# A change to a kernel

A Trainium2 kernel in raw Bass. Each change is traced through the code before it is run; then its result is given, and at the end why.

## The inputs

From the reference program:

~~~python
kernel_name = 'mk_metaformer_d1_conv_nchw1024_d4a4d3'
~~~

The reference program's inputs, by name, type and shape:

~~~text
x: float32 [1, 1024, 64, 64]
L0_conv_log_A: float32 [64]
L0_conv_dt_w: float32 [1, 64]
L0_conv_dt_b: float32 [1]
L0_conv_ln_w: float32 [64, 64]
L0_conv_ln_b: float32 [64, 64]
L0_ffn_in_proj_w: float32 [4096, 1024]
L0_ffn_conv1d_w: float32 [2048, 1, 4]
L0_ffn_conv1d_bias: float32 [2048]
L0_ffn_x_proj_w: float32 [96, 2048]
L0_ffn_dt_proj_w: float32 [2048, 64]
L0_ffn_dt_proj_bias: float32 [2048]
L0_ffn_A_log: float32 [2048, 16]
L0_ffn_D: float32 [2048]
L0_ffn_conv1d_b_w: float32 [2048, 1, 4]
L0_ffn_conv1d_b_bias: float32 [2048]
L0_ffn_x_proj_b_w: float32 [96, 2048]
L0_ffn_dt_proj_b_w: float32 [2048, 64]
L0_ffn_dt_proj_b_bias: float32 [2048]
L0_ffn_A_b_log: float32 [2048, 16]
L0_ffn_D_b: float32 [2048]
L0_ffn_out_proj_w: float32 [1024, 2048]
~~~

## The kernel

This version passes the check below. Parts that the changes do not touch are left out, as marked.

~~~python
from contextlib import ExitStack
import concourse.bass as bass
from concourse import mybir
F32 = mybir.dt.float32
ALU = mybir.AluOpType
ACT = mybir.ActivationFunctionType
P = 128
C = 1024
HW = 4096
ROW = 64
NT = HW // P
KT = C // P
DI = 2048
DB = DI // P
NS = 16
R = 64
XO = R + 2 * NS
T = 512
NCH = HW // T
TB = T // P
TAPS = 4
HALO = TAPS - 1
G = 4
NG = NS // G
NOUT = 6
PN = [0, 3, 6, 9]
VN = [n for n in range(NS) if n not in PN]
NV, NP = len(VN), len(PN)
NW = 4
# ... lines 30 to 48 left out
    def sb(self, name, shape):
        return self.stack.enter_context(self.nc.sbuf_tensor(f"{self.stage}_{name}", shape, F32))
# ... lines 51 to 57 left out
def stage_channel_norm(nc, passed, xn, ident, mean_w, mean_ps, x_d):
    NX = 3
    FULL, LEFT = NT // NX, NT % NX
    with Scope(nc, "n1") as sc:
        xin = sc.sb("xin", [P, NX, KT, P])
# ... lines 63 to 75 left out
        def _(pool):
            nc.gpsimd.memset(ident[:], 0.0).then_inc(const_ready, 1)
            pool.wait_ge(const_ready, 1)
            nc.gpsimd.affine_select(out=ident[:], in_=ident[:], compare_op=ALU.not_equal, fill=1.0, base=0,
# ... lines 80 to 95 left out
        def _(pe):
# ... lines 97 to 99 left out
            def transpose(j, i):
                pe.wait_ge(x_loaded[i], (j + 1) * LOAD)
                pe.wait_ge(normalised, j * NX + i + 1)
                for k in range(KT):
                    last = nc.tensor.matmul(xt[:, i, k * P:(k + 1) * P], xin[:, i, k], ident[:], is_transpose=True,
                                            start=(k % 4 == 0), stop=(k % 4 == 3))
                last.then_inc(transposed, 1)
# ... lines 107 to 122 left out
        def _(dve):
            def statistics(j, i):
                dve.wait_ge(transposed, j * NX + i + 1)
                for h in range(2):
                    last = nc.vector.bn_stats(stats[:, i, h], xt[:, i, h * 512:(h + 1) * 512])
                last.then_inc(chain, 1)
# ... lines 129 to 158 left out
def stage_pixel_variance(nc, xn, mean_w, mean_ps, rstd2):
    with Scope(nc, "n2") as sc:
# ... lines 161 to 189 left out
        def _(pe):
# ... lines 191 to 194 left out
            with pe.Fori(0, NT // 2) as j:
                for s in range(2):
                    pe.wait_ge(squared, j * 2 + s + 1)
                    for h in range(2):
                        last = nc.tensor.matmul(var_ps[:, h * 512:(h + 1) * 512], mean_w[:],
                                                sq[:, s, h * 512:(h + 1) * 512], start=False, stop=False)
                    last.then_inc(summed, 1)
            for h in range(2):
                last = nc.tensor.matmul(var_ps[:, h * 512:(h + 1) * 512], zero[:, 0:P], zero[:], start=False, stop=True)
            last.then_inc(var_done, 1)
def stage_channel_scan(nc, passed, xn, ident, rstd2, mv, x_d, lnw_d, lnb_d, dtw_d, dtb_d, loga_d):
    with Scope(nc, "n3") as sc:
        lnw, lnb, aneg = sc.sb("lnw", [P, NT]), sc.sb("lnb", [P, NT]), sc.sb("aneg", [P, NT])
        dtw, dtb, row_w = sc.sb("dtw", [P, 1]), sc.sb("dtb", [P, 1]), sc.sb("row_w", [P, P])
        xin = sc.sb("xin", [P, 2, KT, P])
# ... lines 210 to 219 left out
        sp_done, decay_done, scan_done = sc.sem("sp_done"), sc.sem("decay_done"), sc.sem("scan_done")
# ... lines 221 to 240 left out
        def _(dve):
# ... lines 242 to 266 left out
            def scan(j):
                for s in range(2):
                    dve.wait_ge(decay_done, j * 2 + s + 3)
                    dve.wait_ge(added, j * 2 + s + 1)
                    nc.vector.tensor_tensor_scan(scanned[:, s], decay[:, s], xn[:, ds(j * (2 * C) + s * C, C)], 0.0,
                                                 ALU.mult, ALU.add).then_inc(scan_done, 1)
                for s in range(2):
                    dve.wait_ge(scan_done, j * 2 + s + 3)
# ... lines 275 to 277 left out
                for s in range(2):
                    hold(dve, added, j * 2 + s + 3, passed)
                    for h in range(2):
                        last = nc.vector.bn_stats(stats[:, s, h], xn[:, ds(j * (2 * C) + s * C + h * 512, 512)])
                    last.then_inc(chain, 1)
# ... lines 283 to 302 left out
        def _(act):
# ... lines 304 to 309 left out
            act.sem_inc(scan_done, 2)
            with act.Fori(0, NT // 2) as j:
                for s in range(2):
                    act.wait_ge(relu_done, j * 2 + s + 1)
                    nc.scalar.activation(mag[:, s], dt_ps[:, s], ACT.Abs, bias=dtb[:]).then_inc(ab_done, 1)
# ... lines 315 to 317 left out
                for s in range(2):
                    act.wait_ge(ab_done, j * 4 + s + 3)
                    nc.scalar.activation(mag[:, s], mag[:, s], ACT.Ln, bias=1.0).then_inc(log_done, 1)
                for s in range(2):
                    act.wait_ge(par_loaded, 5 * LOAD)
                    act.wait_ge(sp_done, j * 2 + s + 1)
                    act.wait_ge(scan_done, j * 2 + s + 1)
# ... lines 325 to 327 left out
        def _(pe):
            def dt_rows(j, ahead):
                for s in range(2):
# ... lines 331 to 333 left out
                    for h in range(2):
                        last = nc.tensor.matmul(dt_ps[:, s, h * 512:(h + 1) * 512], row_w[:],
                                                xn[:, ds(j * (2 * C) + s * C + h * 512, 512)], start=True, stop=True)
                    last.then_inc(dt_done, 1)
            def transpose(j):
                for s in range(2):
                    pe.wait_ge(x_loaded[s], (j + 1) * LOAD)
                    pe.wait_ge(added, j * 2 + s + 1)
                    for k in range(KT):
                        last = nc.tensor.matmul(xt[:, s, k * P:(k + 1) * P], xin[:, s, k], ident[:], is_transpose=True,
                                                start=(k % 4 == 0), stop=(k % 4 == 3))
                    last.then_inc(transposed, 1)
# ... lines 346 to 351 left out
def stage_token_norm(nc, xn, ident, mv, hnT_d, x1T_d, x_pad_d):
    with Scope(nc, "n4") as sc:
# ... lines 354 to 356 left out
        zero = sc.sb("zero", [P, DB * NS])
# ... lines 358 to 390 left out
        def _(act):
# ... lines 392 to 394 left out
            with act.Fori(0, NT // 2) as j:
                for s in range(2):
                    act.wait_ge(stats_ready, 1)
                    act.wait_ge(hn_t, j * 2 + s + 1)
                    nc.scalar.activation(hn[:, s], xn[:, ds(j * (2 * C) + s * C, C)], ACT.Identity,
                                         bias=nmr[:, ds(j * 2 + s, 1)],
# ... lines 401 to 406 left out
        def _(pe):
            pe.sem_inc(hn_t, 2)
            pe.sem_inc(x_t, 2)
            with pe.Fori(0, NT // 2) as j:
                for s in range(2):
                    pe.wait_ge(x_moved, j * 2 + s + 1)
                    pe.wait_ge(x_copied, j * 2 + s + 1)
                    for k in range(KT):
                        last = nc.tensor.matmul(x_ps[:, s, k * P:(k + 1) * P], xs[:, s, k * P:(k + 1) * P], ident[:],
                                                is_transpose=True, start=(k % 4 == 0), stop=(k % 4 == 3))
                    last.then_inc(x_t, 1)
                    pe.wait_ge(normed, j * 2 + s + 1)
                    pe.wait_ge(hn_copied, j * 2 + s + 1)
                    for k in range(KT):
                        last = nc.tensor.matmul(hn_ps[:, s, k * P:(k + 1) * P], hn[:, s, k * P:(k + 1) * P], ident[:],
                                                is_transpose=True, start=(k % 4 == 0), stop=(k % 4 == 3))
                    last.then_inc(hn_t, 1)
# ... lines 424 to 428 left out
            sp.wait_ge(zero_ready, 1)
            for side in (0, HALO + HW):
                sp.dma_start(x_pad_d[:, side:side + HALO].rearrange("(b p) t -> p b t", p=P),
                             zero[:, 0:DB * HALO].rearrange("p (b t) -> p b t", t=HALO)).then_inc(zero_stored, LOAD)
            with sp.Fori(0, NT // 2) as j:
                for s in range(2):
                    sp.wait_ge(x_copied, j * 2 + s + 3)
                    sp.dma_start(x1_v[:, :, ds(j * (2 * P) + s * P, P)],
                                 x_out[:, s].rearrange("p (k t) -> p k t", t=P)).then_inc(x_stored[s], LOAD)
                    sp.wait_ge(hn_copied, j * 2 + s + 3)
                    sp.dma_start(hn_v[:, :, ds(j * (2 * P) + s * P, P)],
                                 hn_out[:, s].rearrange("p (k t) -> p k t", t=P)).then_inc(hn_stored[s], LOAD)
            sp.wait_ge(zero_stored, 2 * LOAD)
            for s in range(2):
                sp.wait_ge(x_stored[s], (NT // 2 + 1) * LOAD)
                sp.wait_ge(hn_stored[s], (NT // 2 + 1) * LOAD)
def stage_scan(nc, rev, ident, hnT_d, win_d, wx_d, wdt_d, convp_d, par_d, skip_d,
               x_pad_d, xc_d, z_d, bc_d, yT_d):
    name = "bwd" if rev else "fwd"
    first = rev
    with Scope(nc, name) as sc:
        hn = sc.sb("hn", [P, KT, T])
        win = sc.sb("win", [P, 2, KT, P])
        diag = sc.sb("diag", [P, 2, TAPS, P])
        wx = sc.sb("wx", [P, 2, XO])
        convp = sc.sb("convp", [P, 2, TAPS + 1])
        x = sc.sb("x", [P, 2, T + HALO])
        xc_out = sc.sb("xc_out", [P, 2, T])
        z_out = sc.sb("z_out", [P, 2, T])
        zero = sc.sb("zero", [P, T])
        proj = sc.sb("proj", [XO, T])
        bcast_b, bcast_c = sc.sb("bcast_b", [P, NS, T]), sc.sb("bcast_c", [P, NS, T])
        par, skip = sc.sb("par", [P, 2, 1 + NS]), sc.sb("skip", [P, 2, 1])
        wdt = sc.sb("wdt", [R, 2, P])
# ... lines 463 to 469 stand in the diff
        hc = sc.sb("hc", [P, NOUT, T])
        hs, hp = sc.sb("hs", [P, NP, T]), sc.sb("hp", [P, NP, T])
        y_out = sc.sb("y_out", [P, 2, TB, P])
        da = sc.ps("da", [P, 3, T])
        h = sc.ps("h", [P, 2, T])
        yT = sc.ps("yT", [P, TB, P])
        proj_ps = sc.ps("proj_ps", [P, T])
        misc = sc.ps("misc", [P, T])
        names = ("setup", "hn_loaded", "diag_done", "in_mm", "in_copied", "conv_mm", "xc_copied", "proj_mm",
                 "proj_closed", "proj_copied", "bc_stored", "dt_mm", "dt_read", "v_done", "abs_exp", "ln_done",
                 "aneg_step", "pre_step", "du_done", "ud_done", "exp_done", "w_done", "scan_done", "hc_done", "h_saved",
                 "hc_used", "hp_done", "hp_used", "yT_copied", "stored", "passed")
        S = {n: sc.sem(n) for n in names}
        b_loaded, c_loaded = [sc.sem(f"b_loaded{g}") for g in range(NG)], [sc.sem(f"c_loaded{g}") for g in range(NG)]
        a_in, p_in, b_in, win_in = ([sc.sem(f"{n}{s}") for s in range(2)] for n in ("a_in", "p_in", "b_in", "win_in"))
        NA = 3
        NPL = 3
        NB = 1
        SCR = 4 * NW - 3
        def t0(k):
            return (NCH - 1) * T - k * T if rev else k * T
        def col(k):
            return t0(k) + HALO
        def flip(ap):
            return ap[:, ::-1] if rev else ap
        last_col = 0 if rev else T - 1
        def h_slot(n):
            if n in PN:
                return hs[:, PN.index(n)]
            return h[:, VN.index(n) % 2]
        def state_at(j, s, end, n):
            if end and s == 1:
                return state[:, n:n + 1]
            return state[:, ds(j * (2 * NS) + (s + 1) * NS + n, 1)]
        def state_before(j, s, n):
            return state[:, ds(j * (2 * NS) + s * NS + n, 1)]
        x_at = 0 if rev else HALO
        tap_at = [HALO - k if rev else k for k in range(TAPS)]
        def chunks(eng, pair, between, prologue):
            prologue()
            with eng.Fori(0, DB // 2) as j:
                pair(eng, j, j, a=True, b=False)
            between()
            with eng.Fori(0, NCH - 1) as k:
                with eng.Fori(0, DB // 2 - 1) as j:
                    pair(eng, k * (DB // 2) + j, j, a=True, b=True, k=k)
                pair(eng, k * (DB // 2) + DB // 2 - 1, DB // 2 - 1, a=True, b=True, k=k, end=True)
            with eng.Fori(0, DB // 2 - 1) as j:
                pair(eng, (NCH - 1) * (DB // 2) + j, j, a=False, b=True, k=NCH - 1)
            pair(eng, NCH * (DB // 2) - 1, DB // 2 - 1, a=False, b=True, k=NCH - 1, end=True)
# ... lines 520 to 527 stand in the diff
        all_stores = base[False, True] + DB * stores[False, True]
        block = sc.block()
        @block.sync
        def _(sp):
            def load_win(s, db):
                sp.dma_start(win[:, s], win_d[ds(db, 1)].rearrange("o p k d -> (o p) k d")).then_inc(win_in[s], LOAD)
            def load_hn(k):
                sp.dma_start(hn[:], hnT_d.rearrange("(k p) t -> p k t", p=P)[:, :, ds(t0(k), T)]
                             ).then_inc(S["hn_loaded"], LOAD)
            def load_a(s, db, k, with_win=True):
                if first and with_win:
                    load_win(s, db)
                if first:
                    halo = x[:, s, T:T + HALO]
                    sp.dma_start(halo, x_pad_d[ds(db * P, P), ds(col(k) + T, HALO)]).then_inc(a_in[s], LOAD)
                else:
                    sp.dma_start(x[:, s], x_pad_d[ds(db * P, P), ds(t0(k), T + HALO)]).then_inc(a_in[s], LOAD)
                sp.dma_start(wx[:, s], wx_d[ds(db, 1)].rearrange("o p k -> (o p) k")).then_inc(a_in[s], LOAD)
                sp.dma_start(convp[:, s], convp_d[ds(db, 1)].rearrange("o p k -> (o p) k")).then_inc(a_in[s], LOAD)
            def load_p(s, u_, db):
                sp.dma_start(wdt[:, s], wdt_d[ds(db, 1)].rearrange("o p k -> (o p) k")).then_inc(p_in[s], LOAD)
                sp.dma_start(par[:, s], par_d[ds(db, 1)].rearrange("o p k -> (o p) k")).then_inc(p_in[s], LOAD)
                sp.dma_start(xc[:, s], xc_d[ds(u_, 1)].rearrange("o p k -> (o p) k")).then_inc(p_in[s], LOAD)
            def load_b(s, u_, db):
                sp.dma_start(skip[:, s], skip_d[ds(db, 1)].rearrange("o p k -> (o p) k")).then_inc(b_in[s], LOAD)
                if not first:
                    load_win(s, db)
            def broadcast(k, ub=None, hn_chunk=None):
                hold(sp, S["proj_copied"], k + 1, S["passed"])
                sp.dma_start(bc_d[ds(k, 1)].rearrange("o n t -> (o n) t"), proj[R:XO, :]).then_inc(S["bc_stored"], LOAD)
                hold(sp, S["bc_stored"], k * LOAD + LOAD, S["passed"])
                for c, g in ((0, 0), (0, 1), (1, 0), (0, 2), (1, 1), (0, 3), (1, 2), (1, 3)):
                    if hn_chunk is not None and (c, g) == (0, 2):
                        load_hn(hn_chunk)
                    if ub is not None and c == 0:
                        hold(sp, S["w_done"], ub * NS + g * G + G, S["passed"])
                    elif ub is not None:
                        in_v, in_p = (sum(n < (g + 1) * G for n in ns) for ns in (VN, PN))
                        hold(sp, S["hc_done"], ub * NV + in_v + 2, S["passed"])
                        hold(sp, S["hp_done"], ub * NP + in_p + NP, S["passed"])
                    dst, sem = ((bcast_b, b_loaded), (bcast_c, c_loaded))[c]
                    src = bc_d[ds(k, 1)][:, c * NS + g * G:c * NS + (g + 1) * G].rearrange("o n t -> (o n) t")
                    sp.dma_start(dst[:, g * G:(g + 1) * G], src.partition_broadcast(P)).then_inc(sem[g], LOAD)
            def pair(eng, m, j, a, b, k=None, end=False, more=True):
# ... lines 572 to 575 left out
                for s in range(2):
                    if not b and first and not end:
                        hold(sp, S["in_mm"], ma * 2 + s + 1, S["passed"])
                        load_win(s, j * 2 + s + 2)
                for s in range(2):
                    db = j * 2 + s
                    ua, ub = ma * 2 + s, m * 2 + s
                    db2 = s if end else db + 2
                    nxt2 = b and (a or not end)
# ... lines 585 to 596 left out
                    if a and b and end and s == 0 and (more or not first):
# ... lines 598 to 603 left out
                    if a and b and end and s == 1:
# ... lines 605 to 613 left out
                    if b:
                        hold(sp, S["exp_done"], ub * NS + (2 * NS + 1), S["passed"])
                        hold(sp, S["ud_done"], ub + 3, S["passed"])
                    if nxt2 and a and (more or not end):
                        load_a(s, db2, ka + 1 if end else ka)
# ... lines 619 to 636 left out
            pair(sp, DB // 2 - 1, DB // 2 - 1, a=True, b=False, end=True)
            between()
            with sp.Fori(0, NCH - 2) as k:
                with sp.Fori(0, DB // 2 - 1) as j:
                    pair(sp, k * (DB // 2) + j, j, a=True, b=True, k=k)
                pair(sp, k * (DB // 2) + DB // 2 - 1, DB // 2 - 1, a=True, b=True, k=k, end=True)
            for k, a in ((NCH - 2, True), (NCH - 1, False)):
                with sp.Fori(0, DB // 2 - 1) as j:
                    pair(sp, k * (DB // 2) + j, j, a=a, b=True, k=k)
                pair(sp, (k + 1) * (DB // 2) - 1, DB // 2 - 1, a=a, b=True, k=k, end=True, more=False)
# ... lines 647 to 650 left out
        def _(pe):
            def dt_matmul(s, loads):
                pe.wait_ge(p_in[s], loads)
                nc.tensor.matmul(misc[:], wdt[:, s], proj[0:R, :], start=True, stop=True).then_inc(S["dt_mm"], 1)
            def in_proj(s, ma, m, chunk_loads, i0, i1, bank=misc[:]):
                if i0 == 0:
                    pe.wait_ge(win_in[s], (ma + 1 if first else m + 1) * LOAD)
                    pe.wait_ge(S["hn_loaded"], chunk_loads)
                for i in range(i0, i1):
                    last = nc.tensor.matmul(bank, win[:, s, i], hn[:, i], start=(i == 0), stop=(i == KT - 1))
                if i1 == KT:
                    last.then_inc(S["in_mm"], 1)
            def convolution(s, ma, bank=misc[:]):
# ... lines 664 to 668 left out
                for i in range(TAPS):
                    last = nc.tensor.matmul(bank, diag[:, s, i], x[:, s, tap_at[i]:tap_at[i] + T], start=(i == 0),
                                            stop=(i == TAPS - 1))
                last.then_inc(S["conv_mm"], 1)
# ... lines 673 to 678 left out
            def close_projection():
                nc.tensor.matmul(proj_ps[0:XO, :], zero[:, 0:XO], zero[:], start=False,
                                 stop=True).then_inc(S["proj_closed"], 1)
            def pair(eng, m, j, a, b, k=None, end=False):
                ma = a_pair(m, b)
                if not b:
                    for s in range(2):
                        if first:
                            pe.wait_ge(S["in_copied"], ma * 2 + s + 1)
                            in_proj(s, ma, m, LOAD, 0, KT, bank=h[:, s])
                    for s in range(2):
                        pe.wait_ge(S["xc_copied"], ma * 2 + s + 1)
                        convolution(s, ma, bank=da[:, s])
                    for s in range(2):
                        projection(s, ma)
                    return
                for s in range(2):
                    ua, ub = ma * 2 + s, m * 2 + s
                    nxt = a or not (end and s == 1)
                    late = a and end and s == 1
                    hn_loads = (k + 2 if first else k + 1) * LOAD
                    with_in = a or not first
                    own_in = with_in and not (end and s == 1)
                    ahead_in = with_in and end and s == 0
                    for n in range(NS):
                        if nxt and n == (LATE if late else 0):
                            pe.wait_ge(S["dt_read"], ub + 1)
                            if late:
                                pe.wait_ge(S["proj_copied"], k + 2)
                                pe.wait_ge(S["xc_copied"], ua + 3)
                            elif a:
                                pe.wait_ge(S["xc_copied"], ua + 2)
                            elif not first:
                                pe.wait_ge(S["in_copied"], ub + 2)
# ... lines 713 to 722 stand in the diff
                            in_proj(1, ma, m, hn_loads, 2 * (n - IN2), 2 * (n - IN2) + 2)
                        if a and n == (0 if late else 13 if end else CONV):
                            pe.wait_ge(S["in_copied"], (ua if first else ub) + (4 if end and s == 0 else 3))
                            if late:
                                pe.wait_ge(S["xc_copied"], ua + 2)
                            convolution(s, ma)
                        if a and not end and n == PROJ:
                            projection(s, ma)
                        if late and n == 4:
# ... lines 732 to 742 stand in the diff
                            if i == 0:
                                pe.wait_ge(S["yT_copied"], ub + 1)
# ... lines 745 to 760 stand in the diff
                dt_matmul(0, NPL * LOAD)
                open_projection()
            def prologue():
                pe.sem_inc(S["hc_used"], NOUT)
                pe.sem_inc(S["hp_used"], NP)
                pe.sem_inc(S["conv_mm"], 2)
                pe.wait_ge(S["setup"], 3)
                open_projection()
            chunks(pe, pair, between, prologue)
            close_projection()
        @block.scalar
# ... lines 772 to 778 stand in the diff
                    nc.scalar.activation(mag[:], v[:], ACT.Abs, bias=par[:, s, 0:1]).then_inc(S["abs_exp"], 1)
                    nc.scalar.activation(v[:], v[:], ACT.Relu, bias=par[:, s, 0:1]).then_inc(S["abs_exp"], 1)
                elif step == 1:
                    nc.scalar.activation(aneg[:, s], par[:, s, 1:1 + NS], ACT.Exp).then_inc(S["aneg_step"], 1)
                    act.wait_ge(S["abs_exp"], b_p1 * 3 - 1)
                    nc.scalar.activation(mag[:], mag[:], ACT.Exp, scale=-1.0).then_inc(S["abs_exp"], 1)
                    act.wait_ge(S["aneg_step"], b_p1 * 2 - 1)
                    nc.scalar.mul(aneg[:, s], aneg[:, s], -1.0).then_inc(S["aneg_step"], 1)
                elif step == 2:
                    act.wait_ge(S["abs_exp"], b_p1 * 3)
                    nc.scalar.activation(mag[:], mag[:], ACT.Ln, bias=1.0).then_inc(S["ln_done"], 1)
            def in_copy(s, ma, m, bank=misc[:]):
                act.wait_ge(S["in_mm"], (ma if first else m) * 2 + s + 1)
                if first:
                    act.wait_ge(a_in[s], (ma + 1) * (NA * LOAD))
                    out = x[:, s, x_at:x_at + T]
                else:
                    act.wait_ge(b_in[s], (m + 1) * (NB * LOAD))
                    out = z_out[:, s]
                nc.scalar.activation(out, bank, ACT.Copy).then_inc(S["in_copied"], 1)
            def xc_copy(s, ma, bank=misc[:]):
                act.wait_ge(a_in[s], (ma + 1) * (NA * LOAD))
                act.wait_ge(S["conv_mm"], ma * 2 + s + 3)
                nc.scalar.activation(xc_out[:, s], bank, ACT.Identity,
                                     bias=convp[:, s, TAPS:TAPS + 1]).then_inc(S["xc_copied"], 1)
            def proj_copy(chunk):
# ... lines 805 to 811 stand in the diff
                act.wait_ge(S["conv_mm"], ma * 2 + s + 1)
                for i in range(TAPS):
                    nc.scalar.activation(diag[:, s, i], ident[:], ACT.Copy,
                                         scale=convp[:, s, i:i + 1]).then_inc(S["diag_done"], 1)
            def save(j, s, end, n):
                if n < 3:
                    nc.scalar.activation(state_before(j, s, NS - 3 + n), h_slot(NS - 3 + n)[:, last_col:last_col + 1],
                                         ACT.Copy).then_inc(S["h_saved"], 1)
                else:
                    nc.scalar.activation(state_at(j, s, end, n - 3), h_slot(n - 3)[:, last_col:last_col + 1],
                                         ACT.Copy).then_inc(S["h_saved"], 1)
            def pair(eng, m, j, a, b, k=None, end=False):
                ma = a_pair(m, b)
                if not b:
                    for s in range(2):
                        diagonal(s, ma)
                        if first:
                            in_copy(s, ma, m, h[:, s])
                    for s in range(2):
                        xc_copy(s, ma, da[:, s])
                    return
                for s in range(2):
                    nxt = a or not (end and s == 1)
                    late = a and end and s == 1
                    with_in = a or not first
                    read_at, ln_steps = (9, (11, 12, 13)) if late else (4, (6, 7, 8))
                    for n in range(NS):
                        act.wait_ge(S["scan_done"], m * 32 + (s * 16 + n - (1 if s == 0 and n < 2 else 2) + SCR))
                        save(j, s, end, n)
                        if n == 0:
                            act.wait_ge(S["pre_step"], m * 4 + s * 2 + 2)
                            act.wait_ge(S["aneg_step"], m * 4 + s * 2 + 2)
                            act.wait_ge(b_in[s], (m + 1) * (NB * LOAD))
                        nc.scalar.activation(da[:, (s * NS + n) % 3], delta[:, s], ACT.Exp,
                                             scale=aneg[:, s, n:n + 1]).then_inc(S["exp_done"], 1)
                        if n == 3:
                            yT_copy(1 - s, m * 2 + s)
                        if n == 10:
                            nc.scalar.activation(ud[:, s], u[:, s], ACT.Copy,
                                                 scale=skip[:, s]).then_inc(S["ud_done"], 1)
                        if nxt and n == read_at:
                            act.wait_ge(p_in[1 - s], (m + s) * (NPL * LOAD) + NPL * LOAD)
                            dt_read(1 - s, m * 2 + s + 2)
                        if nxt and n in ln_steps:
                            softplus_tail(1 - s, m * 2 + s + 2, ln_steps.index(n))
                        if a and n == 5 and not late:
# ... lines 858 to 868 stand in the diff
                        if late and n == 5:
                            xc_copy(1, ma)
                        if late and n == 7:
                            proj_copy(k + 1)
            def between():
                proj_copy(0)
                act.wait_ge(p_in[0], NPL * LOAD)
                act.wait_ge(S["setup"], 4)
                dt_read(0, 1)
                for step in range(3):
                    softplus_tail(0, 1, step)
            def prologue():
                act.sem_inc(S["in_copied"], 2)
                act.sem_inc(S["xc_copied"], 2)
                act.sem_inc(S["exp_done"], NS + 1)
                act.sem_inc(S["ud_done"], 2)
                act.wait_ge(S["setup"], 3)
            chunks(act, pair, between, prologue)
            act.wait_ge(S["stored"], all_stores * LOAD)
            yT_copy(1, NCH * DB)
        @block.gpsimd
# ... lines 890 to 896 stand in the diff
                nc.gpsimd.tensor_scalar(u[:, s], xc[:, s], 10.0, -10.0, ALU.min, ALU.max).then_inc(S["pre_step"], 1)
                pool.wait_ge(S["ln_done"], b + 1)
                pool.wait_ge(S["abs_exp"], b * 3 + 3)
                pool.wait_ge(S["exp_done"], b * NS + 1)
                nc.gpsimd.tensor_tensor(delta[:, s], v[:], mag[:], ALU.add).then_inc(S["pre_step"], 1)
                pool.wait_ge(S["pre_step"], b * 2 + 2)
                nc.gpsimd.tensor_tensor(du[:, s], delta[:, s], u[:, s], ALU.mult).then_inc(S["du_done"], 1)
            def weigh_b(s, b, g, chunk, single=False):
                pool.wait_ge(S["du_done"], b + 1)
                pool.wait_ge(b_loaded[g], chunk * LOAD + LOAD)
                pool.wait_ge(S["scan_done"], b * NS + (g * G + G - NW * G + SCR))
                if single:
                    for i in range(G):
                        nc.gpsimd.tensor_tensor(w[:, g, i], du[:, s], bcast_b[:, g * G + i],
                                                ALU.mult).then_inc(S["w_done"], 1)
                else:
                    nc.gpsimd.tensor_tensor(w[:, g], du[:, s].unsqueeze(1).to_broadcast([P, G, T]),
                                            bcast_b[:, g * G:(g + 1) * G], ALU.mult).then_inc(S["w_done"], G)
            def weigh_c(b, i, chunk):
                n = PN[i]
                pool.wait_ge(c_loaded[n // G], chunk * LOAD + LOAD)
                pool.wait_ge(S["scan_done"], b * NS + (n + 1 + SCR))
                pool.wait_ge(S["hp_used"], b * NP + i + 1)
                nc.gpsimd.tensor_tensor(hp[:, i], hs[:, i], bcast_c[:, n], ALU.mult).then_inc(S["hp_done"], 1)
            def pair(eng, m, j, a, b, k=None, end=False):
                if not b:
                    return
                for s in range(2):
                    ub = m * 2 + s
                    nxt = a or not (end and s == 1)
                    late = a and end and s == 1
                    k2 = k + 1 if late else k
                    p_loads = (m + s) * (NPL * LOAD) + NPL * LOAD
                    weigh_b(s, ub, 2, k)
                    if nxt and not late:
# ... lines 932 to 951 left out
            def prologue():
                pool.sem_inc(S["hp_done"], NP)
                nc.gpsimd.memset(zero[:], 0.0).then_inc(S["setup"], 1)
                nc.gpsimd.memset(state[:], 0.0).then_inc(S["setup"], 1)
            chunks(pool, pair, between, prologue)
        @block.vector
        def _(dve):
            def slot_free(b, n):
                if n in PN:
                    dve.wait_ge(S["hp_done"], b * NP + (PN.index(n) + 1))
                else:
                    dve.wait_ge(S["hc_done"], b * NV + VN.index(n) + 1)
            def pair(eng, m, j, a, b, k=None, end=False):
                ma = a_pair(m, b)
                for s in range(2):
                    if not b:
                        continue
                    def scan(n):
                        p = s * NS + n
                        dve.wait_ge(S["exp_done"], m * 32 + (p + 1 + NS + 1))
                        if n < G or n % G == 0:
                            dve.wait_ge(S["w_done"], m * 32 + (s * 16 + (n + 1 if n < G else n + G)))
                        slot_free(m * 2 + s, n)
                        nc.vector.tensor_tensor_scan(flip(h_slot(n)), flip(da[:, p % 3]),
                                                     flip(w[:, n // G, n % G]),
                                                     state_at(j, s, end, n), ALU.mult,
                                                     ALU.add).then_inc(S["scan_done"], 1)
                    def weigh(n):
                        p, i = s * NS + n, s * NV + VN.index(n)
                        dve.wait_ge(c_loaded[n // G], k * LOAD + LOAD)
                        dve.wait_ge(S["scan_done"], m * 32 + p + 1 + SCR)
                        dve.wait_ge(S["hc_used"], m * (2 * NV) + i + 1)
                        if a or not end or s == 0 or n < NS - 3:
                            dve.wait_ge(S["h_saved"], m * (2 * NS) + (s * NS + n + 4))
                        nc.vector.tensor_tensor(hc[:, i % NOUT], h_slot(n), bcast_c[:, n],
# ... lines 987 to 995 stand in the diff
                nc.vector.memset(h[:], 0.0).then_inc(S["setup"], 1)
            def prologue():
                dve.sem_inc(S["scan_done"], SCR)
                dve.sem_inc(S["hc_done"], 2)
                nc.vector.memset(yT[:], 0.0).then_inc(S["setup"], 1)
            chunks(dve, pair, between, prologue)
def stage_out(nc, passed, ident, yf_d, yb_d, z_d, wout_d, x1T_d, out_d):
    with Scope(nc, "out") as sc:
        wout = sc.sb("wout", [P, KT, DB, P])
        yg = sc.sb("yg", [P, 2, DB, T])
        yf, yb = sc.sb("yf", [P, 2, T]), sc.sb("yb", [P, 2, T])
        z, sz = sc.sb("z", [P, 2, T]), sc.sb("sz", [P, 2, T])
        x1 = sc.sb("x1", [P, 2, T])
        o, test = sc.sb("o", [P, 2, T]), sc.sb("test", [P, 2, T])
        zero, one, minus = sc.sb("zero", [P, T]), sc.sb("one", [P, T]), sc.sb("minus", [P, T])
        yt_ps, o_ps = sc.ps("yt_ps", [P, 2, T]), sc.ps("o_ps", [P, 2, T])
        w_loaded, const_ready = sc.sem("w_loaded"), sc.sem("const_ready")
        y_loaded, x_loaded = [sc.sem(f"y_loaded{s}") for s in range(2)], [sc.sem(f"x_loaded{s}") for s in range(2)]
        o_stored = [sc.sem(f"o_stored{s}") for s in range(2)]
        summed, silu_done, yt_done, gated = sc.sem("summed"), sc.sem("silu_done"), sc.sem("yt_done"), sc.sem("gated")
        o_mm, o_read, o_step, o_done = sc.sem("o_mm"), sc.sem("o_read"), sc.sem("o_step"), sc.sem("o_done")
        STEPS = 6
        block = sc.block()
        def chunks(eng, prepare, project, ahead=0):
            def step(c, g, q):
                q2 = q + ahead
                if q2 < KT:
                    prepare(c + 1, 1 - g, q2)
                elif not (isinstance(c, int) and c + 2 == NCH):
                    prepare(c + 2, g, q2 - KT)
                project(c, g, q)
            for q in range(KT):
                prepare(0, 0, q)
            for q in range(ahead):
                prepare(1, 1, q)
            with eng.Fori(0, NCH // 2 - 1) as i:
                for g in range(2):
                    for q in range(KT):
                        step(i * 2 + g, g, q)
            for q in range(KT):
                step(NCH - 2, 0, q)
            for q in range(KT):
                project(NCH - 1, 1, q)
        @block.sync
        def _(sp):
# ... lines 1041 to 1053 left out
            def project(c, g, q):
                s = q % 2
                hold(sp, o_done, c * KT + q + 1, passed)
                sp.dma_start(x1[:, s], x1T_d[q * P:(q + 1) * P, ds(c * T, T)]).then_inc(x_loaded[s], LOAD)
                hold(sp, o_done, c * KT + q + 3, passed)
                sp.dma_start(out_d[q * P:(q + 1) * P, ds(c * T, T)], o[:, s]).then_inc(o_stored[s], LOAD)
            chunks(sp, prepare, project, ahead=1)
            for s in range(2):
                sp.wait_ge(o_stored[s], (NCH * KT // 2 + 1) * LOAD)
        @block.gpsimd
        def _(pool):
# ... lines 1065 to 1067 left out
            def prepare(c, g, q):
                for s in range(2):
                    pool.wait_ge(y_loaded[s], c * (KT * 3 * LOAD) + (q + 1) * 3 * LOAD)
# ... lines 1071 to 1073 left out
        def _(act):
            def prepare(c, g, q):
                for s in range(2):
                    act.wait_ge(y_loaded[s], c * (KT * 3 * LOAD) + (q + 1) * 3 * LOAD)
# ... lines 1078 to 1080 left out
        def _(pe):
            def prepare(c, g, q):
                for s in range(2):
# ... lines 1084 to 1086 left out
                    for tb in range(TB):
                        last = nc.tensor.matmul(yt_ps[:, s, tb * P:(tb + 1) * P], yf[:, s, tb * P:(tb + 1) * P],
                                                ident[:], is_transpose=True, start=(tb == 0), stop=(tb == TB - 1))
                    last.then_inc(yt_done, 1)
            def project(c, g, q):
                if q == 0:
                    pe.wait_ge(w_loaded, KT * LOAD)
                    pe.wait_ge(gated, c * DB + DB + 2)
                pe.wait_ge(o_read, c * KT + q + 1)
                for b in range(DB):
                    last = nc.tensor.matmul(o_ps[:, q % 2], wout[:, q, b], yg[:, g, b], start=(b == 0),
                                            stop=(b == DB - 1))
                last.then_inc(o_mm, 1)
            chunks(pe, prepare, project)
        @block.vector
        def _(dve):
# ... lines 1103 to 1112 left out
            def project(c, g, q):
                s = q % 2
                def after(step):
                    hold(dve, o_step, c * (KT * STEPS) + (q * STEPS + step), passed)
                dve.wait_ge(const_ready, 3)
                dve.wait_ge(o_mm, c * KT + q + 1)
                dve.wait_ge(o_stored[s], c * (KT // 2 * LOAD) + (q // 2 + 1) * LOAD)
                nc.vector.tensor_copy(o[:, s], o_ps[:, s]).then_inc(o_read, 1)
                dve.wait_ge(o_read, c * KT + q + 3)
# ... lines 1122 to 1124 left out
                for step, (op, bound, value) in ((2, (ALU.is_gt, FMAX, one)), (4, (ALU.is_lt, -FMAX, minus))):
                    dve.wait_ge(o_step, c * (KT * STEPS) + (q * STEPS + step))
# ... lines 1127 to 1129 left out
                dve.wait_ge(o_step, c * (KT * STEPS) + (q * STEPS + STEPS))
                dve.wait_ge(x_loaded[s], c * (KT // 2 * LOAD) + (q // 2 + 1) * LOAD)
                nc.vector.tensor_tensor(o[:, s], o[:, s], x1[:, s], ALU.add).then_inc(o_done, 1)
            chunks(dve, prepare, project)
def metaformer(nc, x, dt_w, dt_b, log_a, ln_w, ln_b, winx, winz, wout, wx, wdt, convp, par, skip, out):
# ... lines 1135 to 1139 left out
    bc = scratch("bc", (NCH, 2 * NS, T))
    yT = [scratch(f"yT{d}", (NCH * DB + 1, P, TB, P)) for d in range(2)]
    with Scope(nc, "all") as top:
        ident = top.sb("ident", [P, P])
        passed = top.sem("passed")
        with Scope(nc, "norm") as sc:
# ... lines 1146 to 1149 left out
            with Scope(nc, "mean") as ms:
                mean_ps = ms.ps("mean_ps", [P, C])
                stage_channel_norm(nc, passed, xn, ident, mean_w, mean_ps, x)
                stage_pixel_variance(nc, xn, mean_w, mean_ps, rstd2)
            stage_channel_scan(nc, passed, xn, ident, rstd2, mv, x, ln_w, ln_b, dt_w, dt_b, log_a)
            stage_token_norm(nc, xn, ident, mv, hnT, x1T, x_pad)
        for rev in (True, False):
            d = int(rev)
            stage_scan(nc, rev, ident, hnT, winx if rev else winz, wx[d], wdt[d], convp[d], par[d], skip[d], x_pad, xc, z, bc,
                       yT[d])
        stage_out(nc, passed, ident, yT[0], yT[1], z, wout, x1T, out)
def kernel(**inputs):
# ... lines 1162 to 1170 left out
    arrays = {
# ... lines 1172 to 1179 left out
        "wout": tiles(g["L0_ffn_out_proj_w"], KT),
    }
    for d, b in enumerate(("", "b_")):
        arrays[f"wx{d}"] = g[f"L0_ffn_x_proj_{b}w"].T.reshape(DB, P, XO)
        arrays[f"wdt{d}"] = g[f"L0_ffn_dt_proj_{b}w"].reshape(DB, P, R).transpose(0, 2, 1)
        arrays[f"convp{d}"] = per_block(g[f"L0_ffn_conv1d_{b}w"], g[f"L0_ffn_conv1d_{b}bias"])
        arrays[f"par{d}"] = per_block(g[f"L0_ffn_dt_proj_{b}bias"], g["L0_ffn_A_b_log" if d else "L0_ffn_A_log"])
# ... lines 1187 to 1191 left out
    both = {n: [ap[f"{n}0"], ap[f"{n}1"]] for n in ("wx", "wdt", "convp", "par", "skip")}
    metaformer(nc, ap["x"], ap["dt_w"], ap["dt_b"], ap["log_a"], ap["ln_w"], ap["ln_b"], ap["winx"], ap["winz"],
               ap["wout"], both["wx"], both["wdt"], both["convp"], both["par"], both["skip"], out)
    r = run_bass_kernel_spmd(nc, [arrays], core_ids=[0])
    return r.results[0]["out"].reshape(1, C, 64, 64)
~~~

## The check

Each version is built for the chip and then run in the instruction-level simulator with its race detector on. The run must end, and the outputs must be finite and agree with the reference within bounds. A version can fail by a data race, a semaphore race, a deadlock, NaN or inf, wrong values, a read of memory that it has not written, or a refusal by the build. The simulator fills memory that was never written with NaN and refuses most reads of bytes that still belong to an earlier tile.

## Change 1, to the kernel above

~~~diff
--- before.py
+++ after.py
@@ -463,7 +463,7 @@
         xc = sc.sb("xc", [P, 2, T])
         state = sc.sb("state", [P, DB * NS])
         aneg = sc.sb("aneg", [P, 2, NS])
-        v = sc.sb("v", [P, T])
+        v, dt = sc.sb("v", [P, T]), sc.sb("dt", [P, T])
         mag = sc.sb("mag", [P, T])
         delta, u, du, ud = (sc.sb(n, [P, 2, T]) for n in ("delta", "u", "du", "ud"))
         w = sc.sb("w", [P, NW, G, T])
@@ -520,8 +520,8 @@
         def a_pair(m, b):
             return m + DB // 2 if b else m
         LATE = 5
-        IN, IN2, CONV, PROJ = 2, 7, 9, 15
-        POOL_AT = [5, 9, 10, 15]
+        IN, IN2, CONV, PROJ, SKIP = 2, 7, 11, 15, 12
+        POOL_AT = [5, 9, 10, 14]
         stores = {(True, False): (2 if first else 1), (True, True): 3, (False, True): (1 if first else 2)}
         base = {(True, False): 0, (True, True): DB * stores[True, False],
                 (False, True): DB * stores[True, False] + DB * (NCH - 1) * stores[True, True]}
@@ -713,10 +713,11 @@
                             dt_matmul(1 - s, (m + s) * (NPL * LOAD) + NPL * LOAD)
                             if late:
                                 open_projection()
-                        if own_in and IN <= n < IN + 4:
+                        per_step = 2 if end else 1
+                        if own_in and IN <= n < IN + KT // per_step:
                             if n == IN:
                                 pe.wait_ge(S["dt_read"], ub + 2)
-                            in_proj(s, ma, m, hn_loads, 2 * (n - IN), 2 * (n - IN) + 2)
+                            in_proj(s, ma, m, hn_loads, per_step * (n - IN), per_step * (n - IN) + per_step)
                         if ahead_in and IN2 <= n < IN2 + 4:
                             if n == IN2:
                                 pe.wait_ge(S["in_copied"], (ua if first else ub) + 3)
@@ -732,11 +733,19 @@
                             projection(0, ma)
                             projection(1, ma)
                             close_projection()
-                        if n == NS - 1:
+                        if n == SKIP:
                             pe.wait_ge(S["ud_done"], ub + 3)
                             for tb in range(TB):
                                 nc.tensor.matmul(yT[:, tb], ud[:, s, tb * P:(tb + 1) * P], ident[:],
                                                  is_transpose=True, start=False, stop=False)
+                        if n in POOL_AT:
+                            i = POOL_AT.index(n)
+                            pe.wait_ge(S["hp_done"], m * (2 * NP) + s * NP + i + 1 + NP)
+                            for tb in range(TB):
+                                last = nc.tensor.matmul(yT[:, tb], hp[:, i, tb * P:(tb + 1) * P], ident[:],
+                                                        is_transpose=True, start=False,
+                                                        stop=False)
+                            last.then_inc(S["hp_used"], 1)
                         if n in VN:
                             i = VN.index(n)
                             pe.wait_ge(S["hc_done"], m * (2 * NV) + s * NV + i + 3)
@@ -745,16 +754,8 @@
                             for tb in range(TB):
                                 last = nc.tensor.matmul(yT[:, tb], hc[:, (s * NV + i) % NOUT, tb * P:(tb + 1) * P],
                                                         ident[:], is_transpose=True, start=(i == 0 and tb == 0),
-                                                        stop=False)
+                                                        stop=(i == NV - 1 and tb == TB - 1))
                             last.then_inc(S["hc_used"], 1)
-                        if n in POOL_AT:
-                            i = POOL_AT.index(n)
-                            pe.wait_ge(S["hp_done"], m * (2 * NP) + s * NP + i + 1 + NP)
-                            for tb in range(TB):
-                                last = nc.tensor.matmul(yT[:, tb], hp[:, i, tb * P:(tb + 1) * P], ident[:],
-                                                        is_transpose=True, start=False,
-                                                        stop=(i == NP - 1 and tb == TB - 1))
-                            last.then_inc(S["hp_used"], 1)
             def between():
                 close_projection()
                 pe.wait_ge(S["proj_copied"], 1)
@@ -772,7 +773,7 @@
         def _(act):
             def dt_read(s, b_p1):
                 act.wait_ge(S["dt_mm"], b_p1)
-                nc.scalar.activation(v[:], misc[:], ACT.Identity, bias=par[:, s, 0:1]).then_inc(S["dt_read"], 1)
+                nc.scalar.activation(dt[:], misc[:], ACT.Identity, bias=par[:, s, 0:1]).then_inc(S["dt_read"], 1)
             def softplus_tail(s, b_p1, step):
                 if step == 0:
                     act.wait_ge(S["v_done"], b_p1)
@@ -805,7 +806,7 @@
                 act.wait_ge(S["proj_closed"], chunk + 1)
                 nc.scalar.activation(proj[:], proj_ps[0:XO, :], ACT.Copy).then_inc(S["proj_copied"], 1)
             def yT_copy(s, b):
-                act.wait_ge(S["hp_used"], b * NP + NP)
+                act.wait_ge(S["hc_used"], b * NV + NOUT)
                 nc.scalar.activation(y_out[:, s], yT[:], ACT.Copy).then_inc(S["yT_copied"], 1)
             def diagonal(s, ma):
                 act.wait_ge(a_in[s], (ma + 1) * (NA * LOAD))
@@ -858,11 +859,11 @@
                             diagonal(s, ma)
                         if a and end and s == 0 and n == 12:
                             diagonal(1, ma)
-                        if with_in and not (end and s == 1) and n == 9:
+                        if with_in and not (end and s == 1) and n == (9 if end else 12):
                             in_copy(s, ma, m)
                         if with_in and end and s == 0 and n == 14:
                             in_copy(1, ma, m)
-                        if a and not end and n == 14:
+                        if a and not end and n == 15:
                             xc_copy(s, ma)
                         if late and n == 2:
                             xc_copy(0, ma)
@@ -890,7 +891,7 @@
         def _(pool):
             def clip_v(b):
                 hold(pool, S["dt_read"], b + 1, S["passed"])
-                nc.gpsimd.tensor_scalar(v[:], v[:], 1e-5, 1.0, ALU.max, ALU.min).then_inc(S["v_done"], 1)
+                nc.gpsimd.tensor_scalar(v[:], dt[:], 1e-5, 1.0, ALU.max, ALU.min).then_inc(S["v_done"], 1)
             def scan_input(s, b, p_loads):
                 pool.wait_ge(p_in[s], p_loads)
                 hold(pool, S["ud_done"], b + 1, S["passed"])
@@ -987,9 +988,9 @@
                                                 ALU.mult).then_inc(S["hc_done"], 1)
                     for n in range(NS):
                         scan(n)
-                        if n - 1 in VN:
-                            weigh(n - 1)
-                    weigh(NS - 1)
+                        if n in VN and VN.index(n) % 2:
+                            weigh(VN[VN.index(n) - 1])
+                            weigh(n)
             def between():
                 dve.wait_ge(S["setup"], 3)
                 dve.wait_ge(S["proj_copied"], 1)
~~~

### Trace

1. The diff, in order.
   - SBUF: `dt` `[P, T]` is added beside `v`.
   - Constants: CONV goes 9→11, PROJ stays 15, SKIP=12 is new, POOL_AT becomes [5, 9, 10, 14].
   - PE `in_proj`: one K block per step when not `end`, two when `end`; bank `misc`.
   - PE: the `ud` transposes into `yT` move from step 15 to 12. The `hp` block moves in front of the `hc` block. `stop` moves to the last `hc` matmul.
   - ACT: `dt_read` writes `dt`; `yT_copy` waits on `hc_used`; `in_copy` goes to step 12 and `xc_copy` to step 15 when not `end`.
   - Pool: `clip_v` reads `dt` and writes `v`.
   - DVE: scans and weighs are regrouped, both weighs of a pair coming after the second scan.

2. `dt` and `v`. `dt` is first written by `dt_read`, and `clip_v` holds on `dt_read` at b+1 before reading it. ACT rewrites `dt` at step 4 or 9. By then ACT has passed `v_done` for the previous unit in `softplus_tail` and `pre_step` at n=0. Pool overwrites `v` for unit b+1 only after `dt_read` of b+1, which ACT issues after waiting on `pre_step` for unit b, raised by the `delta` op that reads `v`. Both reuses are ordered. Growth is 2 KiB per partition, and the operands are SBUF ones for Pool.

3. `misc`, non-end pair. `dt_matmul` runs at PE step 0. At n=2 PE waits `dt_read` ub+2, then K blocks 0..7 run at n=2..9, so 8 blocks with stop at i=7. For `end`, steps 2..5 take two blocks each, again 8. The convolution at n=11 waits `in_copied` at +3, and ACT produces that at its step 12. Could this close a cycle? ACT step 12 waits for `scan_done` at s*16+10+SCR, meaning scans 0..9. Those need hc slots freed by PE steps at or before 10, already issued. No cycle. `xc_copy` at ACT step 15 needs scans through 12, and PROJ at PE step 15 waits for it; weigh(12) is index 8 and needs `hc_used` 9, that is three uses beyond the preset NOUT=6. That holds too.

4. `yT`. The group opens at n=1 with `start=(i == 0 and tb == 0)`. Pool blocks follow at 5, 9, 10, 14 and the skip block at 12, all `start=False`. The last matmul is hc index 11 at n=15. `yT_copy` waits `hc_used` at b*12+6; with preset 6, that is every hc transpose of the units before b. PE matmuls complete in program order by the Trainium skill's TensorE page, so the pool and skip blocks are included. `ud_done` comes at ACT step 10, ahead of PE's skip step. Closed.

5. DVE order. VN = [1, 2, 4, 5, 7, 8, 10, 11, 12, 13, 14, 15]. The odd indices are n = 2, 5, 8, 11, 13, 15. The new sequence is scan 0, 1, 2, weigh 1, 2; scan 3, 4, 5, weigh 4, 5; scan 6, 7, 8, weigh 7, 8; scan 9, 10, 11, weigh 10, 11; scan 12, 13, weigh 12, 13; scan 14, 15, weigh 14, 15. All twelve are weighed once. `h` has two slots; scan 4 (index 2) needs index 0 weighed, which it is. Before the change weigh(13) followed scan(14); now it precedes it.

6. Does each weigh's `h_saved` wait come true with this order? The wait is `m * (2 * NS) + (s * NS + n + 4)`. `h_saved` has no preset in the printed prologues, and ACT adds one per step through `save`. After ACT step q of unit s, the value is m*32 + 16s + q + 1. So weigh(n) needs ACT step n+3.
   - First trip, s=0, weigh(2): value 6, ACT step 5. That step waits `scan_done` 5-2+SCR, meaning three scans (0..2). Done already.
   - Middle, s=0, weigh(13): value 17, the first save of s=1. ACT there waits 16+0-2 = 14 scans, 0..13. Done.
   - s=1, weigh(12): value 32, ACT step 15 of s=1, waiting for 16+15-2 = 29 scans, through scan 12. Done.

7. s=1, weigh(13), m=0. The value is 16+13+4 = 33. The guard `if a or not end or s == 0 or n < NS - 3` holds, since the first b-pairs have a=True. Value 33 is the first save of the next pair, m=1, s=0, step 0. ACT's wait in front of it is `m * 32 + (s * 16 + n - (1 if s == 0 and n < 2 else 2) + SCR)` = 32+0-1+13 = 44. The preset is SCR=13 through `dve.sem_inc(S["scan_done"], SCR)`, so 31 scans are required: all 16 of s=0 and scans 0..14 of s=1.

8. At weigh(13) DVE has issued scans 0..13 of s=1, so `scan_done` can reach only 13+30 = 43. Scan 14 stands behind weigh(13) on the DVE stream. ACT needs 44 to make `save` raise `h_saved` to 33, and DVE needs 33 to reach scan 14. Can another engine raise either? The printed increments of `scan_done` are the DVE scan and preset, and of `h_saved` the ACT `save`. None helps.

9. Is the -1 in ACT's wait genuine? `da` is indexed by p % 3, with 32 % 3 = 2, so the next pair's p=0 reuses slot 0, last read at p=30, which is scan 14 of s=1. The 31-scan demand is the true reuse condition. In the old order weigh(13) came after scan(14), giving 44 exactly. For weigh(15) and weigh(14), the needed ACT steps 2 and 1 want 32 scans, which have been issued.

10. Weighing. The riskier-looking changes, `dt`, `misc` timing and `yT` order, close on the lines above. The cycle in steps 7 and 8 depends on no timing: it is reached at the end of the first b-pair of the first `stage_scan` on every schedule. The forecast is a deadlock between DVE (`h_saved` 33) and ACT (`scan_done` 44).

Verdict before the run: it deadlocks (chance of passing: 3 in 100).

### Result

The version deadlocked.

~~~text
DeadlockException: Deadlock detected!
simulate(): machine quiescent with 14 timeline(s) still parked — deadlock:
  Core 0: DVE waits for ACT, ACT waits for DVE.
  The program has branches, so an instruction said to be still to come may never run.
  Core 0: DVE is stuck at I-6417 (TensorTensor, kernel.py:987): bwd_h_saved (Sem125) is 32 and must be >= 33. ACT I-3738 (Activation, kernel.py:819) adds 1 on each pass of its loop, and ACT is stuck in that loop at I-18511; 127 more instructions would add to it.
  Core 0: ACT is stuck at I-18511 (FusedRegOps, just before kernel.py:819): bwd_scan_done (Sem123) is 43 and must be >= 44. DVE I-5825 (TensorScalarPtr, kernel.py:976) adds 1 on each pass of its loop, and DVE is stuck in that loop at I-6417; 127 more instructions would add to it.
  Core 0: PE is stuck at I-2821 (Matmult, kernel.py:755): bwd_hc_done (Sem124) is 23 and must be >= 24. DVE I-5884 (TensorTensor, kernel.py:987) adds 1 on each pass of its loop, and 
~~~

## Trying a fix

Steps 7 and 8 found it: DVE's `weigh(13)` needs `bwd_h_saved` 33 (has 32), and ACT needs `bwd_scan_done` 44 (has 43), which `scan(14)` must supply. PE's `bwd_hc_done` 24 awaits that same `weigh(13)`; its line is cut. Only `weigh(13)` must follow `scan(14)`.

~~~diff
--- before.py
+++ after.py
@@ -989,7 +989,10 @@
                     for n in range(NS):
                         scan(n)
-                        if n in VN and VN.index(n) % 2:
+                        if n == NS - 2:
+                            weigh(NS - 3)
+                        elif n in VN and VN.index(n) % 2:
                             weigh(VN[VN.index(n) - 1])
-                            weigh(n)
+                            if n != NS - 3:
+                                weigh(n)
             def between():
                 dve.wait_ge(S["setup"], 3)
~~~

The tail becomes scan 12, 13, weigh 12, scan 14, weigh 13, scan 15, weigh 14, 15. `scan(14)` finds its `h` slot free after `weigh(12)` and raises `scan_done` to 44; `scan(15)` finds its slot free after `weigh(13)`. Twelve weighs remain in order, and no space is added. The remaining risk is a race or a second wait cycle in the `end` and `fwd` pairs, which the failing run never reached; left-out Pool and SP lines bear on those. Chance of passing: 84 in 100.

The patched version passed the check.

The pass confirms that the regrouped tail removes the wait cycle and that no second fault shows up in the check; the patched version was not run on a chip. It cures the fault, giving up the adjacent `weigh(12)`, `weigh(13)` pair; for s=0 that order was not needed. "Only `weigh(13)` must follow `scan(14)`" holds for this DVE mend; ACT could instead save before its 31-scan wait, which guards `da`, if that save first waits for the 30 scans through `scan(13)`, whose output it reads. No hunk was tested alone.

## Why change 1 failed

The rule comes from the code: each stream runs in order, so a wait can be met only if the increment it needs does not, through the other engine, sit behind that same wait. Before the change `if n - 1 in VN:` ran each weigh other than the last after the following scan, which protected the seam between pairs.

A chip would hang too (not run): the debugging-hangs page of the Trainium skill lists unsatisfiable semaphore waits as a cause of hangs.

The trace in hindsight. The forecast of the trace was right; steps 7 and 8 decided it, and step 9 correctly tied the extra scan to the reuse of `da` slot 0. Step 3's claim that PROJ "waits for it" rested on the left-out body of `projection`. The failing run settled the cycle only, since DVE stopped at the end of its first pair with b=True and ACT at the start of its second. The patched version ran to the end with the `dt`, `misc` and `yT` changes in place, so the check found no fault in them together.

To carry over. When a change reorders one engine's work so that a consumer moves ahead of a producer on the same stream, recompute each cross-engine wait of the consumer, including at the seam between loop trips, and check that the other engine's own wait can be met by increments that do not sit behind the consumer's wait.
